# A change to a kernel

A Trainium2 kernel in raw Bass. Each change is traced through the code before it is run; then its result is given, and at the end why.

## The inputs

From the reference program:

~~~python
kernel_name = 'mk_conv_preact_d4_conv_nchw1024_r2_3c9fa2'
~~~

The reference program's inputs, by name, type and shape:

~~~text
x: float32 [8, 512, 32, 32]
L0_conv_conv_w: float32 [512, 537]
L0_conv_conv_b: float32 [512]
L1_conv_in_proj_w: float32 [1536, 512]
L1_conv_in_proj_b: float32 [1536]
L1_conv_dw_w: float32 [512, 1, 3]
L1_conv_dw_b: float32 [512]
L1_conv_dbc_w: float32 [34, 512]
L1_conv_dbc_b: float32 [34]
L1_conv_A_log: float32 [2, 8]
L1_conv_Dparam: float32 [2]
L1_conv_mobius: float32 [2, 4]
L1_conv_out_proj_w: float32 [512, 512]
L1_conv_out_proj_b: float32 [512]
L2_conv_weight: float32 [512, 512]
L2_conv_bias: float32 [512, 1]
L3_conv_weight: float32 [512, 512]
L3_conv_bias: float32 [512, 1]
~~~

## The kernel

This version passes the check below. Parts that the changes do not touch are left out, as marked.

~~~python
from contextlib import ExitStack
import numpy as np
import concourse.bass as bass
from concourse import mybir
F32, F16, I32 = mybir.dt.float32, mybir.dt.float16, mybir.dt.int32
ALU, ACT, AX = mybir.AluOpType, mybir.ActivationFunctionType, mybir.AxisListType
P = 128
B, C, H, W = 8, 512, 32, 32
N = H * W
KC = C // P
HALF = 512
NT = N // P
S, HEADS = 8, 2
DH = C // HEADS
J = 1 + 2 * S
ROW = DH + J
# ... lines 17 to 70 left out
    return at, np.concatenate(cols, axis=1)
def build(nc, d):
    at, packed = constants()
    with ExitStack() as ctx:
        def sb(name, shape, dt=F32):
            return ctx.enter_context(nc.sbuf_tensor(name, shape, dt))
        def sem(name):
            return ctx.enter_context(nc.semaphore(name))
# ... lines 79 to 89 left out
        ident, upto, after, same8, after8 = map(const, ("ident", "upto", "after", "same8", "after8"))
        X = (sb("x_even", [P, KC, N]), sb("x_odd", [P, KC, N]))
        buf_a = sb("buf_a", [P, KC * N])
        buf_b = sb("buf_b", [P, KC * N + 16])
        gate = sb("gate", [P, KC, N])
        res = sb("res", [P, KC, N])
# ... lines 96 to 109 left out
        corr = sb("corr", [P, 2 * HALF], F16)
        rank = sb("rank", [P, HEADS, NT], I32)
# ... lines 112 to 124 left out
        conv_out = res[:, 2:4, :]
        yscan = buf_b[:, 0:KC * N].rearrange("p (h c d) -> p h c d", h=HEADS, c=NT)
# ... lines 127 to 131 left out
        near_shifts = bass.AP(near.tensor, near.offset, [list(near.ap[0]), [2 * REACH + 1, NT], [W, 5], [1, 5]])
        factors = rows[:, NT * (PITCH + 2 * REACH + 1):NT * (PITCH + 2 * REACH + 1) + 2 * NT * TAPS] \
            .rearrange("p (a t k) -> p a t k", a=2, t=NT)
        corr_tok = work2[:, 3 * HALF:3 * HALF + NT * TAPS].rearrange("p (t k) -> p t k", t=NT)
# ... lines 136 to 138 left out
        def scratch(z):
            v = X[1 - z][:, :, :].rearrange("p k n -> p (k n)")
# ... lines 141 to 144 left out
        tmp = work2[:, 0:3 * HALF].rearrange("p (b n) -> p b n", b=3)
        diag_room = scan_tmp[:, NT * 96:NT * 96 + 2 * P].rearrange("p (b n) -> p b n", b=2)
        hst = work2[:, :].rearrange("p (c d) -> p c d", c=7)
        bdbc_sb = sb("bdbc_sb", [P, HEADS * J])
        ps = [ctx.enter_context(nc.psum_tensor(f"bank{i}", [P, HALF], F32)) for i in range(8)]
# ... lines 150 to 162 stand in the diff
        d_gram = nc.dram_tensor("d_gram", (NT, P, PITCH), F32, kind="Internal").ap()
        d_norm = nc.dram_tensor("d_norm", (1, N + 2 * REACH), F32, kind="Internal").ap()
        d_scan = [nc.dram_tensor(f"d_scan{h}", (N, ROW), F32, kind="Internal").ap() for h in range(HEADS)]
        d_score = nc.dram_tensor("d_score", (P, HEADS * NT), F32, kind="Internal").ap()
        d_y = [nc.dram_tensor(f"d_y{h}", (N, DH), F32, kind="Internal").ap() for h in range(HEADS)]
        B0, BIN, BCONV, BOUT, BL2, BL3, TAP, WMAX, SCL, INV = 0, 4, 16, 20, 24, 28, 32, 44, 48, 52
        WI = {"L0": 0, "in": 1, "L2": 2, "L3": 3}
        names = """w_in_L0 w_in_in w_in_L2 w_in_L3 w_hi_L0 w_hi_in w_hi_L2 w_hi_L3 w_lo_L0 w_lo_in w_lo_rest
            w_sc_in w_max w_maxc w_maxt w_maxr w_maxb w_scl w_corrz mob_in par_in cst_in score_out score_in0 score_in1 shift_in
            p_abcd p_sqrt p_count p_zero a_neg p_score p_rank a_in a_exp x_in x_out
            pad_zero pad_out gram_mm gram_d norm_t norm_max norm_pow norm_row norm_out norm_in norm_m gram_ev gram_pad
# ... lines 174 to 180 stand in the diff
        per = dict(x_in=16 * KC, x_out=16 * KC,
                   gram_mm=NT, gram_d=NT, norm_t=1, norm_max=2, norm_pow=2, norm_row=1, norm_out=16, norm_in=16, norm_m=2, gram_ev=NT,
                   gram_pad=5, gram_out0=16, gram_out1=16, gram_out2=16, gram_out3=16, gram_in=16 * NT, corr_msk=1, corr_t=2, corr_cp=2, corr_lo=2,
                   l0_done=8, l0_evac=8, l0_add_pool=4, l0_add_dve=4, in_done=24, in_evac=24, out_done=8, out_evac=8, out_add=8,
                   l2_done=8, l2_add=8, l3_done=8, l3_add=8,
                   conv_pad=1, conv_mac=3 * KC, conv_act=KC, tok_mm=KC, tok_ev=KC, dbc_mm=1, sp_z=2,
                   sp_dve=10, sp_act=2, row_ready=1, scattered0=16 * NT, scattered1=16 * NT, scanrows0=16, scanrows1=16,
# ... lines 188 to 194 stand in the diff
                    f"gn_bias{g}": 1, f"gn_hi{g}": KC, f"gn_norm{g}": KC, f"gn_split{g}": KC}
        CMP_STEPS = 3 * NT + 2 * NT - 2 + 1
        SCORES = 5 + 2 * 14
        def wait(eng, name, m, n):
            if n:
                eng.wait_ge(s[name], m * per[name] + n)
# ... lines 201 to 204 left out
                image(2 * j + 2, 0)
            image(B - 1, 1, True)
        def l0_added(eng, m, u):
            wait(eng, "l0_add_pool", m, (u + 2) // 2)
# ... lines 209 to 214 stand in the diff
            return (part,) + half_of(u)
        def is_first(m):
            return isinstance(m, int) and m == 0
# ... lines 218 to 220 left out
        spare = flat(X[1])
        stage = {"L0": spare[:, 0:KC * C], "L2": flat(res)[:, KC * C:2 * KC * C], "L3": buf_b[:, 0:KC * C]}
        in_stage = [flat(gate)[:, 0:3 * C], flat(gate)[:, 3 * C:6 * C], flat(res)[:, 0:3 * C], spare[:, 5 * C:8 * C]]
# ... lines 224 to 237 left out
        def _(eng):
# ... lines 239 to 244 left out
            eng.dma_start(bass.AP(d_norm.tensor, d_norm.offset, [[N + REACH, 2], [1, REACH]]), zero_pad).then_inc(s["pad_out"], 16)
# ... lines 246 to 249 left out
            for k in range(KC):
                eng.dma_start(X[0][:, k, :], d["x"][0, k * P:(k + 1) * P, :]).then_inc(s["x_in"], 16)
# ... lines 252 to 256 left out
            def correlation(m):
                wait(eng, "gram_pad", m, 5)
                def band_in(pair):
                    wait(eng, f"gram_out{pair}", m, 16)
                    for t in (2 * pair, 2 * pair + 1):
                        band = bass.AP(d_gram.tensor, d_gram.offset + t * P * PITCH, [[PITCH + 1, P], [W, 5], [1, 5]])
                        eng.dma_start(corr_tok[:, t, :].rearrange("p (r c) -> p r c", r=5), band).then_inc(s["gram_in"], 16)
                for pair in range(NT // 2):
                    wait(eng, "gram_ev", m, 2 * pair + 2)
# ... lines 266 to 273 left out
                around = bass.AP(d_norm.tensor, d_norm.offset, [[1, P], [P, NT], [1, 2 * REACH + 1]])
                eng.dma_start(near, around).then_inc(s["norm_in"], 16)
            def image(m, z, last=False):
                first = is_first(m)
                for h in range(HEADS):
# ... lines 279 to 286 stand in the diff
                        eng.dma_start(X[1 - z][:, k, :], d["x"][bass.ds(m + 1, 1), k * P:(k + 1) * P, :].rearrange("a p n -> (a p) n")).then_inc(s["x_in"], 16)
                    correlation(m + 1)
                for k in range(KC):
                    wait(eng, "l3_add", m, 2 * k + 2)
                    eng.dma_start(d["out"][bass.ds(m, 1), k * P:(k + 1) * P, :].rearrange("a p n -> (a p) n"), X[z][:, k, :]).then_inc(s["x_out"], 16)
# ... lines 292 to 297 left out
        def _(eng):
# ... lines 299 to 311 left out
            def norms(m):
                for half in range(2):
                    wait(eng, "norm_max", m, half + 1)
                    c = slice(half * NT // 2, (half + 1) * NT // 2)
                    eng.tensor_tensor(square[:, 1, c], square[:, 0, c], minus_half.broadcast_to([P, NT // 2]), ALU.pow).then_inc(s["norm_pow"], 1)
            def l0_adds(m, z):
                for u in range(0, 8, 2):
                    o, c = half_of(u)
                    wait(eng, "l0_evac", m, u + 1)
                    eng.tensor_tensor(X[z][:, o, c], X[z][:, o, c], tmp[:, u % 3, :], ALU.add).then_inc(s["l0_add_pool"], 1)
            def image(m, z, last=False):
# ... lines 323 to 332 left out
                for h in range(HEADS):
# ... lines 334 to 336 left out
                    for t in range(NT):
                        eng.indirect_dma_start(d_scan[h], bass.IndirectOffsetOnAxis(ap=rank[:, h, t:t + 1], axis=0),
                                               rows4[:, h, t, :], None).then_inc(s[f"scattered{h}"], 16)
                def diagonal(h):
                    wait(eng, "fac_8", m, 5 * h + 5)
                    wait(eng, "m_ev", m, 2 * h)
                    eng.tensor_tensor(diag.rearrange("p (c b t) -> p c b t", c=NT, t=T8),
                                      md8[:, :].rearrange("p (c t) -> p c t", c=NT).unsqueeze(2).broadcast_to([P, NT, 16, T8]),
# ... lines 345 to 363 stand in the diff
                if not last:
                    norms(m + 1)
                rstd(m, 3)
                if not last:
# ... lines 368 to 379 left out
        def _(eng):
# ... lines 381 to 409 left out
            def inv(name):
                return par[:, INV + WI[name]:INV + WI[name] + 1]
            def normalize(m, g, k, x):
# ... lines 413 to 420 stand in the diff
                act(normed[:, k % 2, :], x[:, k, :], ACT.Identity, bias=st[g][:, k, 5:6], scale=st[g][:, k, 4:5]).then_inc(s[f"gn_norm{g}"], 1)
            def late_weights():
                eng.wait_ge(s["w_scl"], 8)
# ... lines 424 to 430 left out
            def shifts_copy(m, half):
                wait(eng, "corr_t", m, half + 1)
                act(corr[0:96, half * HALF:(half + 1) * HALF], shift_ps[0:96, :], ACT.Copy).then_inc(s["corr_cp"], 1)
            def l0_evac(m, u):
                o, _ = half_of(u)
                wait(eng, "l0_done", m, u + 1)
                if u >= 3:
# ... lines 438 to 444 stand in the diff
                act(tmp[:, u % 3, :], ps[out_bank[u]][:, :], ACT.Silu, bias=par[:, BOUT + o:BOUT + o + 1]).then_inc(s["out_evac"], 1)
            def in_evac(m, q):
                part, o, c = in_unit_at(q)
# ... lines 448 to 450 left out
                else:
                    dst = (gate, res)[part - 1][:, o, c]
                col = BIN + (0, 8, 4)[part] + o
                act(dst, ps[in_bank[q]][:, :], ACT.Silu, bias=par[:, col:col + 1], scale=inv("in")).then_inc(s["in_evac"], 1)
                if part == 1:
                    wait(eng, "in_evac", m, q + 1)
                    act(dst, dst, ACT.Silu).then_inc(s["silu2"], 1)
# ... lines 458 to 460 left out
            def tok_evac(m, k):
                wait(eng, "tok_mm", m, k + 1)
                for half in range(2):
                    ins = act(rows4[:, k // 2, 4 * half:4 * half + 4, (k % 2) * P:(k % 2) * P + P],
                              ps[tok_banks[k % 2][half]][:, :].rearrange("p (t c) -> p t c", t=4), ACT.Copy)
                ins.then_inc(s["tok_ev"], 1)
            def image(m, z, last=False):
# ... lines 468 to 474 left out
                def filler(n):
                    for _ in range(n):
# ... lines 477 to 488 left out
                def scan_decays(h):
                    wait(eng, "fac_mm", m, 2 * h + 2)
                    act(gam[32 * h:32 * h + 8, :], ps[7][32 * h:32 * h + 8, 320:328], ACT.Exp,
                        scale=par[32 * h:32 * h + 8, 60:61]).then_inc(s["fac_gam"], 1)
                def scan_exp(h, n):
                    factor = (pfac, qfac, arg8[:, :, :].rearrange("p a s -> p (a s)"))[n]
                    wait(eng, "fac_arg", m, 3 * h + n + 1)
                    act(factor, factor, ACT.Exp).then_inc(s["fac_exp"], 1)
                def scan_factors(h):
                    for half in range(2):
                        wait(eng, "fac_tp", m, 4 * h + half + 1)
                        act(pT[:, half * HALF:(half + 1) * HALF], ps[3 + half][:, :], ACT.Copy,
                            scale=const("keep")[:, h:h + 1]).then_inc(s["fac_ptq"], 1)
                    for half in range(2):
                        wait(eng, "fac_tp", m, 4 * h + half + 3)
                        act(qT[:, half * HALF:(half + 1) * HALF], ps[5 + half][:, :], ACT.Copy).then_inc(s["fac_ptq"], 1)
                def scan_y(h, j):
                    wait(eng, "y_mm", m, 4 * h + j + 1)
                    act(yscan[:, h, 2 * j:2 * j + 2, :], ps[3 + j % 2][:, :].rearrange("p (c d) -> p c d", c=2),
                        ACT.Copy).then_inc(s["y_ev"], 1)
# ... lines 509 to 570 left out
        def _(eng):
            TT, TS, STT = eng.tensor_tensor, eng.tensor_scalar, eng.scalar_tensor_tensor
# ... lines 573 to 593 left out
            def score_steps(h):
# ... lines 595 to 597 left out
                return [
                    lambda: TS(nr, xs, a, b, ALU.mult, ALU.add),
                    lambda: TS(dr, xs, cc, dd, ALU.mult, ALU.add),
                    lambda: TS(di, ys, cc, None, ALU.mult),
                    lambda: TS(dr, dr, 1e-6, None, ALU.add),
                    lambda: STT(out, di, -1.3, dr, ALU.mult, ALU.add),
                    lambda: TT(nr, nr, out, ALU.mult),
                    lambda: STT(out, dr, 1.3, di, ALU.mult, ALU.add),
                    lambda: STT(out, ys, a, out, ALU.mult, ALU.mult),
                    lambda: TT(nr, nr, out, ALU.add),
                    lambda: TT(dr, dr, dr, ALU.mult),
                    lambda: TT(di, di, di, ALU.mult),
                    lambda: TT(dr, dr, di, ALU.add),
# ... lines 611 to 619 left out
            def maxima(name, views, col):
                eng.wait_ge(s["w_in_" + name], 16 * len(views) if name != "L0" else 16 * (KC + 3))
                for n, v in enumerate(views):
                    ins = eng.tensor_reduce(wmax[:, col + n:col + n + 1], v, AX.X, ALU.max, apply_absolute_value=True)
                    ins.then_inc(s["w_max"], 1)
            def scales(first, n, rnd):
                eng.wait_ge(s["w_maxt"], rnd + 1)
                eng.tensor_reduce(par[0:n, 62:63], ps[7][0:n, 0:P], AX.X, ALU.max).then_inc(s["w_maxr"], 1)
# ... lines 628 to 632 left out
                eng.tensor_copy(par[:, SCL + first:SCL + first + n], ps[7][:, 0:n]).then_inc(s["w_scl"], 1)
# ... lines 634 to 636 left out
                TS(invs, scl, float(14 << 23), float(-(13 << 23)), ALU.max, ALU.add).then_inc(s["w_scl"], 1)
                eng.wait_ge(s["w_scl"], 4 * rnd + 3)
                TS(scl, invs, -1.0, float(254 << 23), ALU.mult, ALU.add).then_inc(s["w_scl"], 1)
# ... lines 640 to 642 left out
                           ALU.mult, ALU.subtract)
            maxima("L0", [v for _, v in wchunks["L0"]] + [corr_stage], 0)
            eng.wait_ge(s["w_max"], 5)
            eng.tensor_reduce(par[:, 44:45], wmax[:, 0:5], AX.X, ALU.max).then_inc(s["w_maxc"], 1)
# ... lines 647 to 654 stand in the diff
                mean, second, sq = (st[g][:, :, j] for j in range(3))
                n = 0
                wait(eng, f"gn_raw{g}", m, 3 * KC)
                if g >= 2:
# ... lines 659 to 663 left out
                TT(second, second, sq, ALU.add).then_inc(s[f"gn_stat{g}"], 1)
            def variance(m, g):
                mean, second, sq, var = (st[g][:, :, j] for j in range(4))
                wait(eng, f"gn_sum{g}", m, 1)
# ... lines 668 to 671 left out
                STT(var, second, EPS, sq, ALU.add, ALU.subtract).then_inc(s[f"gn_var{g}"], 1)
                if g >= 2:
                    TT(mean, mean, shift[:, g - 2, :], ALU.add).then_inc(s[f"gn_var{g}"], 1)
# ... lines 675 to 683 left out
            def input_stats(m, z):
                wait(eng, "x_in", m, per["x_in"])
                for k in range(KC):
                    stats(m, 0, k, 0, X[z])
                    stats(m, 0, k, 1, X[z])
                    if k:
                        aggregate(m, 0, k - 1)
                aggregate(m, 0, KC - 1)
# ... lines 692 to 703 left out
            def late_scales():
# ... lines 705 to 708 left out
                eng.tensor_reduce(par[:, 44:47], wmax[:, 5:17].rearrange("p (w k) -> p w k", k=KC), AX.X, ALU.max).then_inc(s["w_maxc"], 1)
                scales(1, 3, 1)
            def late_lows():
# ... lines 712 to 716 left out
                TT(shift[:, 0, :], par[:, BL2:BL2 + KC], par[:, BL3:BL3 + KC], ALU.add).then_inc(s["shift_in"], 1)
# ... lines 718 to 723 left out
            def count_ranks(h):
# ... lines 725 to 732 left out
                for t in range(NT):
# ... lines 734 to 747 left out
                    STT(cmp_tile[:, 1, :], tile, own, cmp_tile[:, 0, :], ALU.is_lt, ALU.add).then_inc(s["p_count"], 1)
                    c += 1
                    eng.wait_ge(s["p_count"], c)
                    eng.tensor_reduce(counts[:, 2, q:q + 1], cmp_tile[:, 1, :], AX.X, ALU.add).then_inc(s["p_count"], 1)
# ... lines 752 to 754 left out
                eng.tensor_reduce(own, counts[:, :, NT * h:NT * h + NT].rearrange("p a q -> p q a"), AX.X, ALU.add).then_inc(s["p_count"], 1)
                assert c + 1 == CMP_STEPS * (h + 1)
                eng.wait_ge(s["p_count"], c + 1)
                eng.tensor_copy(rank[:, h, :], own).then_inc(s["p_rank"], 1)
            def gram_evac(m, t):
                a, z = (64 if t == 0 else 0), (WIN - 64 if t == NT - 1 else WIN)
                wait(eng, "gram_mm", m, (t | 1) + 1)
                eng.tensor_copy(gram[:, t, 2 + a:2 + z], gram_ps(t)[:, a:z]).then_inc(s["gram_ev"], 1)
            def diagonal_of(m, t):
                wait(eng, "gram_ev", m, t + 1)
                if t >= 2:
                    wait(eng, "gram_d", m, t - 1)
                eng.tensor_tensor_reduce(diag_room[:, t % 2, :], gram[:, t, 2 + 64:2 + 64 + P], ident, 1.0, 0.0,
                                         ALU.mult, ALU.add, square[:, 0, t:t + 1]).then_inc(s["gram_d"], 1)
            def largest(m, half):
                c = slice(half * NT // 2, (half + 1) * NT // 2)
                wait(eng, "gram_d", m, (half + 1) * NT // 2)
# ... lines 772 to 787 left out
            def corr_low(m, half):
                wait(eng, "corr_cp", m, half + 1)
                c = slice(half * HALF, (half + 1) * HALF)
                TT(corr[32:64, c], shift_ps[32:64, :], corr[32:64, c], ALU.subtract).then_inc(s["corr_lo"], 1)
            def l0_unit(m, z, u):
                o, c = half_of(u)
                if u % 2:
                    wait(eng, "l0_evac", m, u + 1)
                    TT(X[z][:, o, c], X[z][:, o, c], tmp[:, u % 3, :], ALU.add).then_inc(s["l0_add_dve"], 1)
                    stats(m, 1, o, 0, X[z])
                    wait(eng, "l0_add_dve", m, o + 1)
                    eng.nop(nofuse=True)
                    stats(m, 1, o, 1, X[z])
# ... lines 801 to 813 stand in the diff
                STT(X[z][:, o, c], ps[(l2_bank if stage == 2 else l3_bank)[u]][:, :], par[:, INV + stage:INV + stage + 1],
                    X[z][:, o, c], ALU.mult, ALU.add).then_inc(s[f"l{stage}_add"], 1)
            def l2_stats(m, z, u):
                wait(eng, "l2_add", m, u + 1)
                eng.nop(nofuse=True)
                stats(m, 3, u // 2, u % 2, X[z])
            def image(m, z, last=False):
                first = is_first(m)
                for k in range(KC):
# ... lines 823 to 828 left out
                    TS(dst, src[:, 1:N + 1], w[1], par[:, BCONV + k:BCONV + k + 1], ALU.mult, ALU.add).then_inc(s["conv_mac"], 1)
                    wait(eng, "conv_mac", m, 3 * k + 1)
                    STT(dst, src[:, 0:N], w[0], dst, ALU.mult, ALU.add).then_inc(s["conv_mac"], 1)
                    wait(eng, "conv_mac", m, 3 * k + 2)
                    STT(dst, src[:, 2:N + 2], w[2], dst, ALU.mult, ALU.add).then_inc(s["conv_mac"], 1)
                wait(eng, "dbc_mm", m, 1)
                dbc = rows4[:, :, :, DH:ROW]
                for h in range(HEADS):
                    ins = TT(rows4[:, h, :, DH:ROW], ps[0][:, 0:NT * HEADS * J].rearrange("p (t h j) -> p h t j", t=NT, h=HEADS)[:, h],
                             bdbc_sb[:, h * J:(h + 1) * J].unsqueeze(1).broadcast_to([P, NT, J]), ALU.add)
                    ins.then_inc(s["sp_z"], 1)
# ... lines 840 to 844 left out
                TS(v(5), v(4), 1.0, None, ALU.add).then_inc(s["sp_dve"], 1)
                wait(eng, "sp_dve", m, 2)
                TS(v(7), v(5), -1.0, None, ALU.add).then_inc(s["sp_dve"], 1)
# ... lines 848 to 851 left out
                TT(v(7), v(7), v(3), ALU.add).then_inc(s["sp_dve"], 1)
                TT(v(6), v(6), v(3), ALU.add).then_inc(s["sp_dve"], 1)
# ... lines 854 to 859 left out
                STT(pre, pre, 0.0, v(6), ALU.max, ALU.add).then_inc(s["sp_dve"], 1)
                wait(eng, "sp_dve", m, 10)
                for h in range(HEADS):
                    ins = TT(rows4[:, h, :, DH + 1:DH + 1 + S], rows4[:, h, :, DH + 1:DH + 1 + S],
                             rows4[:, h, :, DH].unsqueeze(2).broadcast_to([P, NT, S]), ALU.mult)
                ins.then_inc(s["row_ready"], 1)
# ... lines 866 to 869 left out
                    eng.wait_ge(s["x_out"], m * per["x_out"])
                scan_factors(m, 0, z)
                scan_masks(m, 1)
# ... lines 873 to 896 stand in the diff
                for u in range(8):
                    out_unit(m, z, u)
                    if u < 2 and not last:
# ... lines 900 to 909 stand in the diff
                    gram_evac(m + 1, 1)
                variance(m, 2)
                if not last:
# ... lines 913 to 915 left out
                for k in range(KC):
                    if not last:
# ... lines 918 to 920 left out
                if not last:
# ... lines 922 to 925 left out
                for u in range(8):
# ... lines 927 to 929 left out
                    if u > 2 and u % 2:
                        aggregate(m, 3, u // 2 - 1)
                    if u == 3 and not last:
                        norms_out(m + 1)
                    if u == 6 and not last:
                        corr_factors(m + 1)
                l2_stats(m, z, 7)
                aggregate(m, 3, KC - 1)
                moments(m, 3)
                if not last:
# ... lines 940 to 942 left out
                if not last:
# ... lines 944 to 946 left out
                if not last:
# ... lines 948 to 950 left out
                if not last:
                    l0_unit(m + 1, 1 - z, 2)
                split(m, 3, 3)
                if not last:
                    for u in range(3, 8):
                        l0_unit(m + 1, 1 - z, u)
                        if u % 2:
                            aggregate(m + 1, 1, u // 2 - 1)
                    aggregate(m + 1, 1, KC - 1)
# ... lines 960 to 975 left out
            def scan_masks(m, h):
                dt, _, cst_c = scan_columns(h)
                wait(eng, f"scanrows{h}", m, 16)
                wait(eng, "fac_mm", m, 2 * h)
# ... lines 980 to 982 left out
                TT(mv[:, 0], dtg, left.unsqueeze(1).broadcast_to([P, NT, G]), ALU.mult).then_inc(s["fac_mv"], 1)
                TT(mv[:, 1], dtg, right.unsqueeze(1).broadcast_to([P, NT, G]), ALU.mult).then_inc(s["fac_mv"], 1)
                TT(mv8[:, :, :], dt.unsqueeze(2).broadcast_to([P, NT, T8]),
                   const("within8").unsqueeze(1).broadcast_to([P, NT, T8]), ALU.mult).then_inc(s["fac_mv"], 1)
                TT(mvc[:, :, :, :], cst_c.unsqueeze(2).broadcast_to([P, NT, T8, S]),
                   const("eq8").unsqueeze(1).unsqueeze(3).broadcast_to([P, NT, T8, S]), ALU.mult).then_inc(s["fac_mv"], 1)
            def scan_factors(m, h, z):
                _, wgt, cst_c = scan_columns(h)
                pfac, qfac, _, _ = scratch(z)
                a = amat[:, h, :].unsqueeze(1)
                wait(eng, "fac_mm", m, 2 * h + 2)
                wait(eng, "fac_gam", m, h + 1)
                wait(eng, "dh_mm", m, 4 * h)
                wait(eng, "fac_tp", m, 4 * h)
                def exponents(n):
                    dst, lo, cols = ((pfac, 0, P), (qfac, P, P), (arg8[:, :, :].rearrange("p a s -> p (a s)"), 2 * P, 64))[n]
                    TT(dst.rearrange("p (c s) -> p c s", s=S), ps[7][:, lo:lo + cols].unsqueeze(2).broadcast_to([P, cols, S]),
                       a.broadcast_to([P, cols, S]), ALU.mult).then_inc(s["fac_arg"], 1)
# ... lines 1001 to 1004 left out
                wait(eng, "fac_exp", m, 3 * h + 1)
                TT(p4, p4, wgt.unsqueeze(2).broadcast_to([P, NT, G, S]), ALU.mult).then_inc(s["fac_pq"], 1)
                wait(eng, "fac_exp", m, 3 * h + 2)
                TT(q4, q4, cst_c.unsqueeze(2).broadcast_to([P, NT, G, S]), ALU.mult).then_inc(s["fac_pq"], 1)
                wait(eng, "fac_exp", m, 3 * h + 3)
                a8 = arg8[:, :, :].rearrange("p (c t) s -> p c t s", c=NT)
                TT(arg8[:, :, :], ps[0][:, :].rearrange("p (a s) -> p a s", s=S), arg8[:, :, :], ALU.mult).then_inc(s["fac_8"], 1)
                wait(eng, "fac_8", m, 5 * h + 1)
                TT(a8, a8, wgt.unsqueeze(2).broadcast_to([P, NT, T8, S]), ALU.mult).then_inc(s["fac_8"], 1)
                wait(eng, "fac_8", m, 5 * h + 2)
                wait(eng, "fac_diag", m, h)
                eng.tensor_reduce(md8[:, :], arg8[:, :, :], AX.X, ALU.add).then_inc(s["fac_8"], 1)
                wait(eng, "fac_8", m, 5 * h + 3)
                m8 = md8[:, :].rearrange("p (c t) -> p c t", c=NT)
                TT(m8, m8, const("within8").unsqueeze(1).broadcast_to([P, NT, T8]), ALU.mult).then_inc(s["fac_8"], 1)
                wait(eng, "fac_8", m, 5 * h + 4)
                TT(m8, m8, deq8[:, h, :].unsqueeze(1).broadcast_to([P, NT, T8]), ALU.add).then_inc(s["fac_8"], 1)
            def scan_states(m, h):
                hp = slice(32 * h, 32 * h + 8)
                for c in range(NT - 1):
                    wait(eng, "dh_mm", m, 4 * h + c // 2 + 1)
                    inc = ps[dh_bank(c)][hp, (c % 2) * DH:(c % 2 + 1) * DH]
                    if c == 0:
                        eng.tensor_copy(hst[hp, 0, :], inc).then_inc(s["h_st"], 1)
                    else:
                        wait(eng, "h_st", m, 7 * h + c)
                        STT(hst[hp, c, :], hst[hp, c - 1, :], gam[hp, c:c + 1], inc, ALU.mult, ALU.add).then_inc(s["h_st"], 1)
                wait(eng, "fac_diag", m, h + 1)
                for half in range(2):
                    wait(eng, "mm_m", m, 2 * h + half + 1)
                    c = slice(half * HALF, (half + 1) * HALF)
                    TT(mmat[:, c], ps[3 + half][:, :], diag[:, c], ALU.add).then_inc(s["m_ev"], 1)
# ... lines 1037 to 1052 left out
            for u in range(8):
                l0_unit(0, 0, u)
                if u > 2 and u % 2:
                    aggregate(0, 1, u // 2 - 1)
            aggregate(0, 1, KC - 1)
# ... lines 1058 to 1064 left out
        def _(eng):
# ... lines 1066 to 1068 left out
            def exchange(rnd, n):
                eng.wait_ge(s["w_maxc"], rnd + 1)
                eng.transpose(ps[7][0:n, 0:P], par[:, WMAX:WMAX + n], ident).then_inc(s["w_maxt"], 1)
                eng.wait_ge(s["w_maxr"], 2 * rnd + 2)
                mm(ps[7][:, 0:n], const("ones")[0:n, :], par[0:n, WMAX:WMAX + n], True, True).then_inc(s["w_maxb"], 1)
            exchange(0, 1)
            eng.wait_ge(s["w_scl"], 1)
            def gn_sum(m, g):
                wait(eng, f"gn_stat{g}", m, per[f"gn_stat{g}"])
                mm(gn_ps[g], const("group_mean"), st[g][:, :, 0:2], True, True).then_inc(s[f"gn_sum{g}"], 1)
            def passes(wname, col, g, k, c, bank, start, stop):
                oc = slice(col * P, (col + 1) * P)
                his, los = gn_hi_of[g], gn_lo_of[g]
                a = ((w_hi[wname], his), (w_hi[wname], los), (w_lo[wname], his))
# ... lines 1083 to 1091 stand in the diff
                        for n, (l, r) in enumerate(((a_hi, a_hi), (a_hi, a_lo), (a_lo, a_hi))):
                            ins = mm(gram_ps(t)[:, a:z], l[:, k, tok], r[:, k, win], k == 0 and n == 0, k == KC - 1 and n == 2)
                    ins.then_inc(s["gram_mm"], 1)
                    if t == 3 and between:
                        between()
# ... lines 1097 to 1099 left out
            def shifts_to_rows(m, half):
                if half == 0:
                    wait(eng, "gram_ev", m, NT)
# ... lines 1103 to 1106 left out
                for t in range(4):
                    ins = eng.transpose(shift_ps[0:96, t * P:(t + 1) * P],
                                        corr3[:, 4 * half + t].rearrange("p a k -> p (a k)"), ident)
                ins.then_inc(s["corr_t"], 1)
            def l0_main(u):
                o, c = half_of(u)
                for k in range(KC):
                    passes("L0", o, 0, k, c, l0_bank[u], k == 0, False)
            def l0_corr(m, u):
                o, c = half_of(u)
                wait(eng, "corr_lo", m, u % 2 + 1)
                mm(ps[l0_bank[u]][:, :], w_corr[0:96, o * P:(o + 1) * P], corr[0:96, c], False, True).then_inc(s["l0_done"], 1)
            def layer(m, stage, bank_ready, after_second=None, after_fifth=None):
                banks = (l2_bank, l3_bank)[stage - 2]
                for k in range(KC):
                    wait(eng, f"gn_split{stage}", m, k + 1)
                    for u in range(4):
                        o, c = half_of(u)
                        if k == 0:
                            bank_ready(u)
                        ins = passes(f"L{stage}", o, stage, k, c, banks[u], k == 0, k == KC - 1)
                        if k == KC - 1:
                            ins.then_inc(s[f"l{stage}_done"], 1)
                    if after_second and k == 1:
                        after_second()
                for u in range(4, 8):
                    o, c = half_of(u)
                    bank_ready(u)
                    for k in range(KC):
                        ins = passes(f"L{stage}", o, stage, k, c, banks[u], k == 0, k == KC - 1)
                    ins.then_inc(s[f"l{stage}_done"], 1)
                    if after_fifth and u == 4:
                        after_fifth()
            def image(m, z, last=False):
                first = is_first(m)
                pfac, qfac, pT, qT = scratch(z)
                def in_unit(q, ready=lambda k: None):
# ... lines 1144 to 1152 left out
                    for k in range(KC):
                        ready(k)
                        ins = passes("in", (0, 2, 1)[part] * KC + o, 1, k, c, in_bank[q], k == 0, k == KC - 1)
                    ins.then_inc(s["in_done"], 1)
# ... lines 1157 to 1165 left out
                def tokens(k):
# ... lines 1167 to 1175 left out
                    for t in range(NT):
                        lhsT = conv_out[:, k % 2, t * P:(t + 1) * P]
                        ins = mm(ps[0][:, t * HEADS * J:(t + 1) * HEADS * J], lhsT, w_dbc[:, k, :],
                                 k == 0 and t == 0, k == KC - 1)
                        if k == KC - 1 and t == NT - 1:
                            ins.then_inc(s["dbc_mm"], 1)
                    for t in range(NT):
                        ins = eng.transpose(ps[tok_banks[k % 2][t // 4]][:, (t % 4) * P:(t % 4 + 1) * P],
                                            conv_out[:, k % 2, t * P:(t + 1) * P], ident)
                    ins.then_inc(s["tok_mm"], 1)
# ... lines 1186 to 1188 left out
                def scan_sums(h):
                    wait(eng, "fac_mv", m, 4 * h + 4)
# ... lines 1191 to 1200 left out
                    mm(b7[0:40, 320:328], const("ones")[:, 0:40], r[:, :, DH], True, True).then_inc(s["fac_mm"], 1)
                    if h == 0:
                        wait(eng, "sp_z", m, 2)
                    else:
                        wait(eng, "fac_8", m, 1)
                    mm(ps[0][:, :].rearrange("p (c t s) -> p c t s", c=NT, t=T8).rearrange("p c t s -> p (c t s)"), same8,
                       mvc[:, :, :, :].rearrange("p c t s -> p (c t s)"), True, True).then_inc(s["fac_mm"], 1)
                def scan_inner(h):
# ... lines 1209 to 1211 left out
                    else:
                        wait(eng, "y_ev", m, 4)
                        wait(eng, "h_st", m, 7)
                    for a, f in enumerate((pfac, qfac)):
                        wait(eng, "fac_pq", m, 2 * h + a + 1)
                        for c in range(NT):
                            ins = eng.transpose(ps[3 + 2 * a + c // 4][:, (c % 4) * P:(c % 4 + 1) * P],
                                                f[:, c * P:(c + 1) * P], ident)
                            if c % 4 == 3:
                                ins.then_inc(s["fac_tp"], 1)
                    for half in range(2):
                        wait(eng, "fac_ptq", m, 4 * h + (3 if half == 0 else 4))
                        for c in range(4 * half, 4 * half + 4):
                            ins = mm(ps[3 + half][:, (c % 4) * P:(c % 4 + 1) * P], pT[:, c * P:(c + 1) * P],
                                     qT[:, c * P:(c + 1) * P], True, True)
                        ins.then_inc(s["mm_m"], 1)
                    far = FAR_GROUP[h] * S
                    for c in range(NT - 1):
                        if c >= 4 and c % 2 == 0:
                            wait(eng, "h_st", m, 7 * h + c - 2)
                        ins = mm(ps[dh_bank(c)][32 * h:32 * h + 8, (c % 2) * DH:(c % 2 + 1) * DH],
                                 pfac[:, c * P + far:c * P + far + S], r[:, c, 0:DH], True, True)
                        if c % 2 == 1 or c == NT - 2:
                            ins.then_inc(s["dh_mm"], 1)
                def scan_y(h):
                    r = rows4[:, h]
                    far = FAR_GROUP[h] * S
                    for c in range(NT):
                        j = c // 2
                        wait(eng, "m_ev", m, 2 * h + 2)
                        if j >= 2:
                            wait(eng, "y_ev", m, 4 * h + j - 1)
                        out = ps[3 + j % 2][:, (c % 2) * DH:(c % 2 + 1) * DH]
                        ins = mm(out, mmat[:, c * P:(c + 1) * P], r[:, c, 0:DH], True, c == 0)
                        if c > 0:
                            wait(eng, "h_st", m, 7 * h + c)
                            ins = mm(out, qT[far:far + S, c * P:(c + 1) * P], hst[far:far + S, c - 1, :], False, True)
                        if c % 2 == 1:
                            ins.then_inc(s["y_mm"], 1)
# ... lines 1251 to 1253 left out
                scan_sums(1)
                filler(1)
                scan_y(0)
# ... lines 1257 to 1319 stand in the diff
                    eng.wait_ge(s["w_lo_rest"], 2 * KC)
                layer(m, 2, l2_bank_ready, after_fifth=None if last else lambda: norm_rows(m + 1))
                if last:
                    gn_sum(m, 3)
                else:
# ... lines 1325 to 1327 left out
                    gn_sum(m, 3)
# ... lines 1329 to 1343 left out
                def l3_bank_ready(u):
                    if last:
                        wait(eng, "l2_add", m, (5, 6, 7, 8, 3, 4, 0, 0)[u])
                    elif u < 6:
# ... lines 1348 to 1350 left out
                layer(m, 3, l3_bank_ready, after_second=None if last else lambda: gn_sum(m + 1, 1))
            gn_sum(0, 0)
            gram_of(0)
            eng.wait_ge(s["w_lo_L0"], KC + 1)
            l0_main(0)
            wait(eng, "gram_ev", 0, 2)
# ... lines 1357 to 1360 left out
            wait(eng, "gram_ev", 0, 4)
            l0_main(2)
            wait(eng, "gram_ev", 0, 6)
# ... lines 1364 to 1377 left out
def kernel(**inputs):
# ... lines 1379 to 1381 left out
    _, packed = constants()
# ... lines 1383 to 1411 left out
~~~

## The check

Each version is built for the chip and then run in the instruction-level simulator with its race detector on. The run must end, and the outputs must be finite and agree with the reference within bounds. A version can fail by a data race, a semaphore race, a deadlock, NaN or inf, wrong values, a read of memory that it has not written, or a refusal by the build. The simulator fills memory that was never written with NaN and refuses most reads of bytes that still belong to an earlier tile.

## Change 1, to the kernel above

~~~diff
--- before.py
+++ after.py
@@ -150,13 +150,13 @@
         gn_ps = [ps[7][:, 2 * KC * g:2 * KC * (g + 1)].rearrange("p (k a) -> p k a", k=KC) for g in range(4)]
         norm_ps = ps[7][0:NT, P:2 * P]
         shift_ps = ps[6]
-        gram_bank = (1, 2, 5, 6)
+        gram_bank = (5, 6, 1, 2)
         gram_ps = lambda t: ps[gram_bank[t // 2]][:, (t % 2) * WIN:(t % 2 + 1) * WIN]
         tok_banks = ((4, 5), (6, 3))
-        yt_banks = ((3, 4), (5, 6), (3, 4), (3, 4))
+        yt_bank = ((3, 4), (5, 6), (3, 3), (4, 4))
         dh_bank = lambda c: 5 + (c // 2) % 2
-        in_bank = (3, 4, 0, 1, 2, 3, 1, 2) + (1, 2) * 7 + (1, 3)
-        out_bank = (0, 1, 2, 5, 6, 3, 4, 0)
+        in_bank = (3, 4, 0, 1, 2, 3, 1, 2) + (1, 2) * 7 + (1, 4)
+        out_bank = (0, 1, 2, 5, 6, 0, 1, 2)
         l2_bank = (3, 4, 0, 1, 2, 5, 3, 4)
         l0_bank = (0, 1, 2, 5, 3, 4, 0, 1)
         l3_bank = (2, 5, 3, 4, 0, 1, 2, 5)
@@ -174,7 +174,7 @@
             gram_out0 gram_out1 gram_out2 gram_out3 gram_in corr_msk corr_t corr_cp corr_lo
             l0_done l0_evac l0_add_pool l0_add_dve in_done in_evac out_done out_evac out_add l2_done l2_add l3_done l3_add
             conv_pad conv_mac conv_act tok_mm tok_ev dbc_mm sp_z sp_dve sp_act row_ready scattered0 scattered1 scanrows0 scanrows1
-            fac_mv fac_mm fac_arg fac_exp fac_gam fac_pq fac_8 fac_diag fac_tp fac_ptq mm_m m_ev dh_mm h_st y_mm y_ev y_out0 y_out1 y_in0 y_in1
+            fac_mv fac_mm fac_arg fac_exp fac_gam fac_pq fac_8 fac_diag fac_tp fac_ptq mm_m m_ev dh_mm h_st y_mm y_ev y_out0 y_out1 y_in00 y_in01 y_in10 y_in11
             yt_mm y_gate y_res silu2 half_in""".split()
         gn_names = [f"gn_{what}{g}" for g in range(4) for what in ("raw", "stat", "sum", "var", "rstd", "bias", "hi", "norm", "split")]
         s = {n: sem(n) for n in names + gn_names}
@@ -188,7 +188,7 @@
                    fac_mv=8, fac_mm=2 * HEADS, fac_arg=3 * HEADS, fac_exp=3 * HEADS, fac_gam=HEADS, fac_pq=2 * HEADS,
                    fac_8=5 * HEADS, fac_diag=HEADS, fac_tp=4 * HEADS, fac_ptq=4 * HEADS, mm_m=2 * HEADS,
                    m_ev=2 * HEADS, dh_mm=4 * HEADS, h_st=7 * HEADS, y_mm=4 * HEADS, y_ev=4 * HEADS,
-                   y_out0=16, y_out1=16, y_in0=16 * NT, y_in1=16 * NT, yt_mm=KC, y_gate=2 * KC, y_res=2 * KC, silu2=8)
+                   y_out0=64, y_out1=64, y_in00=8 * NT, y_in01=8 * NT, y_in10=8 * NT, y_in11=8 * NT, yt_mm=2 * KC, y_gate=2 * KC, y_res=2 * KC, silu2=8)
         for g in range(4):
             offset = 1 if g >= 2 else 0
             per |= {f"gn_raw{g}": 3 * KC, f"gn_stat{g}": 2 + offset, f"gn_sum{g}": 1, f"gn_var{g}": 3 + offset, f"gn_rstd{g}": 1,
@@ -209,6 +209,9 @@
             wait(eng, "l0_add_dve", m, (u + 1) // 2)
         def half_of(u):
             o, half = divmod(u, 2)
+            return o, slice(half * HALF, (half + 1) * HALF)
+        def out_unit_of(u):
+            half, o = divmod(u, KC)
             return o, slice(half * HALF, (half + 1) * HALF)
         def in_unit_at(q):
             part, u = divmod(q, 8)
@@ -279,8 +282,10 @@
                     wait(eng, f"scattered{h}", m, 16 * NT)
                     eng.dma_start(rows4[:, h], d_scan[h].rearrange("(c p) r -> p c r", p=P)).then_inc(s[f"scanrows{h}"], 16)
                 for h in range(HEADS):
-                    wait(eng, "y_ev", m, 4 * (h + 1))
-                    eng.dma_start(d_y[h].rearrange("(c p) r -> p c r", p=P), yscan[:, h]).then_inc(s[f"y_out{h}"], 16)
+                    for j in range(4):
+                        wait(eng, "y_ev", m, 4 * h + j + 1)
+                        eng.dma_start(d_y[h].rearrange("(c p) r -> p c r", p=P)[:, 2 * j:2 * j + 2, :],
+                                      yscan[:, h, 2 * j:2 * j + 2, :]).then_inc(s[f"y_out{h}"], 16)
                 if not last:
                     wait(eng, "y_mm", m, 4 * HEADS)
                     for k in range(KC):
@@ -345,19 +350,19 @@
                                       const("block16").unsqueeze(1).unsqueeze(3).broadcast_to([P, NT, 16, T8]),
                                       ALU.mult).then_inc(s["fac_diag"], 1)
                 def gather(h):
-                    wait(eng, f"y_out{h}", m, 16)
+                    wait(eng, f"y_out{h}", m, 64)
                     wait(eng, "y_mm", m, 4 * (h + 1))
                     eng.nop(nofuse=True)
                     for t in range(NT):
                         eng.indirect_dma_start(ytok[h][:, t, :], None, d_y[h],
-                                               bass.IndirectOffsetOnAxis(ap=rank[:, h, t:t + 1], axis=0)).then_inc(s[f"y_in{h}"], 16)
+                                               bass.IndirectOffsetOnAxis(ap=rank[:, h, t:t + 1], axis=0)).then_inc(s[f"y_in{h}{2 * t // NT}"], 16)
                 diagonal(0)
                 diagonal(1)
                 gather(0)
                 gather(1)
                 if not last:
                     rstd(m + 1, 0)
-                    wait(eng, "yt_mm", m, KC)
+                    wait(eng, "yt_mm", m, 2 * KC)
                     eng.nop(nofuse=True)
                     pads(m + 1)
                 rstd(m, 2)
@@ -413,8 +418,8 @@
                 if k == 0:
                     wait(eng, f"gn_bias{g}", m, 1)
                 if k == 0 and g == 2:
-                    wait(eng, "y_out0", m, 16)
-                    wait(eng, "y_out1", m, 16)
+                    wait(eng, "y_out0", m, 64)
+                    wait(eng, "y_out1", m, 64)
                 act(gn_hi_of[g][:, k, :], x[:, k, :], ACT.Identity, bias=st[g][:, k, 5:6], scale=st[g][:, k, 4:5]).then_inc(s[f"gn_hi{g}"], 1)
                 if k >= 2:
                     wait(eng, f"gn_split{g}", m, k - 1)
@@ -438,7 +443,7 @@
                     l0_added(eng, m, u - 3)
                 act(tmp[:, u % 3, :], ps[l0_bank[u]][:, :], ACT.Relu, bias=par[:, B0 + o:B0 + o + 1], scale=inv("L0")).then_inc(s["l0_evac"], 1)
             def out_evac(m, u):
-                o, _ = half_of(u)
+                o, _ = out_unit_of(u)
                 wait(eng, "out_done", m, u + 1)
                 if u >= 3:
                     wait(eng, "out_add", m, u - 2)
@@ -647,8 +652,8 @@
             scales(0, 1, 0)
             def stats(m, g, k, half, x):
                 eng.bn_stats(bn[g][:, k, half, :], x[:, k, half * HALF:(half + 1) * HALF]).then_inc(s[f"gn_raw{g}"], 1)
-            def aggregate(m, g, k):
-                wait(eng, f"gn_raw{g}", m, 3 * k + 2)
+            def aggregate(m, g, k, raw=None):
+                wait(eng, f"gn_raw{g}", m, 3 * k + 2 if raw is None else raw)
                 eng.nop(nofuse=True)
                 eng.bn_aggr(st[g][:, k, 0:2], bn[g][:, k, :, :]).then_inc(s[f"gn_raw{g}"], 1)
             def moments(m, g):
@@ -801,13 +806,13 @@
                 else:
                     wait(eng, "l0_add_pool", m, o + 1)
             def out_unit(m, z, u):
-                o, c = half_of(u)
+                o, c = out_unit_of(u)
                 wait(eng, "out_evac", m, u + 1)
                 STT(X[z][:, o, c], tmp[:, u % 3, :], shift[:, 0, o:o + 1], X[z][:, o, c], ALU.add, ALU.add).then_inc(s["out_add"], 1)
             def out_stats(m, z, u):
                 wait(eng, "out_add", m, u + 1)
                 eng.nop(nofuse=True)
-                stats(m, 2, u // 2, u % 2, X[z])
+                stats(m, 2, u % KC, u // KC, X[z])
             def add_unit(m, z, u, stage):
                 o, c = half_of(u)
                 wait(eng, f"l{stage}_done", m, u + 1)
@@ -873,24 +878,28 @@
                 scan_states(m, 0)
                 scan_factors(m, 1, z)
                 scan_states(m, 1)
-                def gated(k):
-                    wait(eng, "yt_mm", m, k + 1)
+                def gated(n, k, half):
+                    wait(eng, "yt_mm", m, n + 1)
                     wait(eng, "silu2", m, 8)
                     wait(eng, "in_evac", m, 16 + 2 * k + 2)
-                    for half in range(2):
-                        c = slice(half * HALF, (half + 1) * HALF)
-                        TT(gate[:, k, c], ps[yt_banks[k][half]][:, :], gate[:, k, c], ALU.mult).then_inc(s["y_gate"], 1)
-                        wait(eng, "y_gate", m, 2 * k + half + 1)
-                        TT(gate[:, k, c], gate[:, k, c], res[:, k, c], ALU.add).then_inc(s["y_res"], 1)
-                gated(0)
-                gated(1)
+                    c = slice(half * HALF, (half + 1) * HALF)
+                    TT(gate[:, k, c], ps[yt_bank[k][half]][:, :], gate[:, k, c], ALU.mult).then_inc(s["y_gate"], 1)
+                    wait(eng, "y_gate", m, n + 1)
+                    TT(gate[:, k, c], gate[:, k, c], res[:, k, c], ALU.add).then_inc(s["y_res"], 1)
+                gated(0, 0, 0)
+                gated(1, 0, 1)
+                gated(2, 1, 0)
+                gated(3, 1, 1)
+                gated(4, 2, 0)
+                gated(5, 3, 0)
                 if not last:
                     input_stats(m + 1, 1 - z)
-                gated(2)
+                gated(6, 2, 1)
                 if not last:
                     variance(m + 1, 0)
+                gated(7, 3, 1)
+                if not last:
                     bias(m + 1, 0)
-                gated(3)
                 if not last:
                     split(m + 1, 0, 0)
                     split(m + 1, 0, 1)
@@ -900,10 +909,11 @@
                         split(m + 1, 0, 2 + u)
                     if u:
                         out_stats(m, z, u - 1)
-                    if u > 2 and u % 2:
-                        aggregate(m, 2, u // 2 - 1)
+                    if u > KC + 1:
+                        aggregate(m, 2, u - KC - 2, u)
                 out_stats(m, z, 7)
-                aggregate(m, 2, KC - 1)
+                aggregate(m, 2, KC - 2, 2 * KC)
+                aggregate(m, 2, KC - 1, 2 * KC + KC - 1)
                 moments(m, 2)
                 if not last:
                     gram_evac(m + 1, 0)
@@ -1083,9 +1093,11 @@
                 for n, (w, v) in enumerate(a):
                     ins = mm(ps[bank][:, :], w[:, k, oc], v[:, k, c], start and n == 0, stop and n == 2)
                 return ins
-            def gram_of(m, between=None):
+            def gram_of(m, between=None, bank_ready=lambda t: None):
                 wait(eng, "gn_split0", m, KC)
                 for t in range(NT):
+                    if t % 2 == 0:
+                        bank_ready(t)
                     a, z = (64 if t == 0 else 0), (WIN - 64 if t == NT - 1 else WIN)
                     tok, win = slice(t * P, (t + 1) * P), slice(t * P - 64 + a, t * P - 64 + z)
                     for k in range(KC):
@@ -1257,63 +1269,74 @@
                 scan_inner(1)
                 filler(2)
                 scan_y(1)
-                def y_chunk(k):
-                    if k == 0:
+                def y_chunk(k, half):
+                    if k == 0 and half == 0:
                         wait(eng, "y_ev", m, 4 * HEADS)
                         wait(eng, "h_st", m, 7 * HEADS)
-                    if k % 2 == 0:
-                        wait(eng, f"y_in{k // 2}", m, 16 * NT)
+                    wait(eng, f"y_in{k // 2}{half}", m, 8 * NT)
                     if k >= 2:
-                        wait(eng, "y_gate", m, (2, 6)[k - 2])
-                    for t in range(NT):
-                        ins = eng.transpose(ps[yt_banks[k][t // 4]][:, (t % 4) * P:(t % 4 + 1) * P],
+                        wait(eng, "y_gate", m, (1, 2, 5, 6)[2 * half + k - 2])
+                    for t in range(4 * half, 4 * half + 4):
+                        ins = eng.transpose(ps[yt_bank[k][half]][:, (t % 4) * P:(t % 4 + 1) * P],
                                             ytok[k // 2][:, t, (k % 2) * P:(k % 2 + 1) * P], ident)
                     ins.then_inc(s["yt_mm"], 1)
                 def out_part(u, k):
-                    o, c = half_of(u)
+                    o, c = out_unit_of(u)
                     return mm(ps[out_bank[u]][:, :], w_out[:, k, o * P:(o + 1) * P], gate[:, k, c], k == 0, k == KC - 1)
                 if first:
                     eng.wait_ge(s["par_in"], 16 * 10)
-                y_chunk(0)
-                y_chunk(1)
+                for k in (0, 1):
+                    y_chunk(k, 0)
+                    y_chunk(k, 1)
                 wait(eng, "in_evac", m, 23)
                 for k in (0, 1):
-                    wait(eng, "y_res", m, 2 * k + 2)
+                    wait(eng, "y_res", m, 2 * k + 1)
                     for u in range(3):
                         out_part(u, k)
-                for u in (3, 4):
-                    out_part(u, 0)
-                    out_part(u, 1)
+                out_part(3, 0)
+                out_part(3, 1)
+                wait(eng, "y_res", m, 4)
+                out_part(4, 0)
                 filler(1)
+                out_part(4, 1)
+                y_chunk(2, 0)
                 wait(eng, "in_evac", m, 24)
-                y_chunk(2)
+                y_chunk(3, 0)
+                wait(eng, "y_res", m, 5)
+                out_part(0, 2)
+                out_part(1, 2)
+                wait(eng, "y_res", m, 6)
+                for u in range(4):
+                    if u >= 2:
+                        out_part(u, 2)
+                    out_part(u, 3).then_inc(s["out_done"], 1)
+                    if u < 2:
+                        y_chunk(2 + u, 1)
                 if not last:
                     gn_sum(m + 1, 0)
-                wait(eng, "y_res", m, 6)
-                for u in range(5):
-                    out_part(u, 2)
-                    if u == 0:
-                        y_chunk(3)
+                wait(eng, "y_res", m, 7)
+                out_part(4, 2)
                 wait(eng, "y_res", m, 8)
-                for u in range(5):
-                    out_part(u, 3).then_inc(s["out_done"], 1)
+                out_part(4, 3).then_inc(s["out_done"], 1)
                 for u in range(5, 8):
-                    if u == 7:
-                        wait(eng, "out_evac", m, 1)
+                    wait(eng, "out_evac", m, u - 4)
                     for k in range(KC):
                         ins = out_part(u, k)
                     ins.then_inc(s["out_done"], 1)
                 if last:
                     gn_sum(m, 2)
                 else:
-                    wait(eng, "out_evac", m, 5)
-                    gram_of(m + 1, lambda: gn_sum(m, 2))
+                    gram_of(m + 1, lambda: gn_sum(m, 2), lambda t: wait(eng, "out_evac", m, (4, 5, 7, 8)[t // 2]))
                 def l2_bank_ready(u):
-                    if u < 3:
-                        wait(eng, "out_evac", m, 6 + u)
+                    if u < 2:
+                        wait(eng, "y_gate", m, 2 * KC)
+                    elif u == 2:
+                        wait(eng, "out_evac", m, 6)
                     elif u < 6:
-                        if not last:
-                            wait(eng, "gram_ev", m + 1, 2 * (u - 2))
+                        if last:
+                            wait(eng, "out_evac", m, (7, 8, 4)[u - 3])
+                        else:
+                            wait(eng, "gram_ev", m + 1, (6, 8, 2)[u - 3])
                     else:
                         wait(eng, "l2_add", m, u - 5)
                 if first:
~~~

### Trace

1. Hunks in order.
 - `gram_bank` becomes (5,6,1,2). `yt_banks` becomes `yt_bank` ((3,4),(5,6),(3,3),(4,4)). The last `in_bank` goes 3 to 4. `out_bank` becomes (0,1,2,5,6,0,1,2).
 - Semaphores `y_in0/1` split into `y_in00..11`. `per`: y_out 64, y_inXX 8*NT=64, `yt_mm` 8.
 - New `out_unit_of` (half-major).
 - SP: each `d_y` store becomes four. Pool: gather waits 64 and increments the split semaphores; pads wait for `yt_mm` 8.
 - ACT: `y_out` waits of 64; `out_evac` uses the new unit order.
 - DVE: `aggregate(raw)`, `out_unit`, `out_stats`, `gated(n,k,half)`, new order.
 - PE: `gram_of(bank_ready)`, `y_chunk(k,half)`, new out sequence, `l2_bank_ready`.

2. Semaphores. The printed names and the 36 gn names come to about 149, under the 256 of a NeuronCore. The gather index `2 * t // NT` is 0 for t=0..3 and 1 for t=4..7, so each semaphore receives 4*16=64 = `8 * NT`. PE waits for the full 64, so no partial count is relied on. `y_out{h}` receives 4*16=64, and every printed wait asks for 64. Closed by equal totals.

3. Stores of y. Store j waits `y_ev` 4h+j+1 and reads chunks 2j and 2j+1, which `scan_y(h, j)` on ACT wrote before that increment. Could image m+1's store overwrite `d_y` while image m gathers? `y_ev` of m+1 follows PE matmuls that come after PE's `y_in` waits of m. Ordered.

4. yt order. PE: (0,0) bank 3, (0,1) 4, (1,0) 5, (1,1) 6, (2,0) 3, (3,0) 4, (2,1) 3, (3,1) 4. The DVE calls n=0..7 carry the same pairs. Reuse waits on `y_gate`: (2,0) waits 1 (n=0 read bank 3), (3,0) waits 2, (2,1) waits 5 (n=4), (3,1) waits 6 (n=5). Each names the last reader of its bank.

5. Filler q=23 now uses bank 4. Is n=1's read of bank 4 over? `wait(eng, "y_res", m, 4)` stands before `filler(1)`, so n=0..3 are done. `y_chunk(3, 0)` overwrites bank 4 only after `in_evac` 24. The hidden bank waits of `in_unit` are not needed for this.

6. Out matmuls. Units 0..3 are half 0. k=0 waits `y_res` 1 (n=0) and k=1 waits 3 (n=2), which also frees bank 5 for unit 3. Unit 4 (half 1, bank 6) follows `y_res` 4. k=2 half 0 waits 5, k=3 half 0 waits 6, k=2 half 1 waits 7, k=3 half 1 waits 8. Units 5, 6, 7 reuse banks 0, 1, 2 after `out_evac` 1, 2, 3. Done increments occur in order 0..7. All match.

7. Deadlock around `gn_sum(m + 1, 0)`? DVE runs gated 0..5, input_stats, gated(6), variance. gated(6) needs `yt_mm` 7, issued before `gn_sum`. PE's `y_res` 8 wait needs gated(7), which follows variance, whose `gn_sum0` is already issued. No cycle.

8. Statistics. At u=6 six stats are issued and `aggregate(0, raw=6)` needs stats 0 and 4. At u=7 `aggregate(1, raw=7)` needs stat 5, increment 6. `aggregate(2, raw=8)` needs stat 6, increment 8. `aggregate(3, raw=11)` covers stat 7, increment 9. The total is 12 = 3*KC. Correct.

9. Steady-state gram. t=0 bank 5 waits `out_evac` 4 (unit 3), t=2 bank 6 waits 5, t=4 bank 1 waits 7 (unit 6), t=6 bank 2 waits 8. `gn_sum(m, 2)` after t=3 needs all of DVE's out stats, which need no later PE work. L2: u=0,1 banks 3,4 wait `y_gate` 8; u=2 bank 0 waits `out_evac` 6; u=3 bank 1 waits `gram_ev` 6 (t=4,5); u=4 bank 2 waits 8; u=5 bank 5 waits 2. In the last image the waits 7, 8, 4 are right as well. The new map is respected here.

10. Image 0's prologue also uses `gram_bank`, and no hunk touches it:
 `gram_of(0)`, `l0_main(0)`, `wait(eng, "gram_ev", 0, 2)`, four hidden lines, `wait(eng, "gram_ev", 0, 4)`, `l0_main(2)`, `wait(eng, "gram_ev", 0, 6)`.
 `l0_bank` is (0,1,2,5,...). Under the old map `gram_ev` 2, 4, 6 freed banks 1, 2, 5, exactly the banks of L0 units 1, 2, 3. Under the new map they free banks 5, 6, 1. Bank 2 holds t=6,7 and is free only at `gram_ev` 8.

11. So `l0_main(2)` issues `passes("L0", ...)` with start into `ps[2]` on a wait of 4, which does not cover DVE's `eng.tensor_copy(gram[:, t, 2 + a:2 + z], gram_ps(t)[:, a:z])` for t=6 and 7, the reads of bank 2. `gram_of(0)` issued all eight windows earlier, so only the DVE reads could remain outstanding, and nothing printed orders them before this write. If unit 1 sits in the hidden lines, it meets the same problem in bank 1 (needs 6, has 2).

12. Might something else order it? `w_lo_L0` is waited before `l0_main(0)`; its producer and place relative to `gram_evac` are left out. Lines 1357 to 1360 might hold a wait that implies all evacuations, such as a late weight exchange. The staged waits 4 and 6 would be redundant in the passing code if such an order existed. `l0_main(0)` lasts twelve 512-column matmuls, so timing may hide wrong data, but that duration is no ordering. The Trainium skill's PSUM page has a TensorE write and a VectorE read of one bank and quadrant raise a collision, and asks for a semaphore guard by bank.

13. Weighing. The steady-state rewrite is consistent in banks, counts and order. The likely fault is the untouched prologue: an L0 unit there overwrites gram windows guarded by waits that fit the old `gram_bank`. Finite wrong values could follow if the overwrite wins, but the unordered PE write against the DVE read comes first. The forecast is a data race on PSUM banks 1 and 2 in image 0, with some doubt left by the hidden lines.

Verdict before the run: it fails with a data race (chance of passing: 23 in 100).

### Result

The version failed with a data race.

~~~text
PsumBankConflict: PSUM bank conflict (core 0): PE WRITE(bank1) and the earlier DVE READ(bank1) both use PSUM bank 1, partitions 0-31, and nothing orders them: the earlier instruction is DVE instruction #90 and engine PE is only synchronized with DVE instructions through #77.
Prior Instruction I-2553 : DVE TensorCopy wait:S[gram_mm]>=6 out=[dt.float32@rows_set+1302:[[4368, 128], [1, 256]]] in=[dt.float32@bank1_set+256:[[512, 128], [1, 256]]]  update:S[gram_ev]++1
Current Instruction I-5358 :  PE Matmult wait:S[gram_ev]>=2 out=[dt.float32@bank1_set:[[512, 128], [1, 512]]] in=[dt.float16@buf_a_set+512:[[8192, 128], [1, 512]], dt.float16@w0_hi_set:[[2048, 128], [1, 128]]] start_tensor_calc=True stop_tensor_calc=False tile_size=(128, 128) tile_position=(0, 0) 
~~~

## Trying a fix

Steps 10 and 11 found this fault. The PE `Matmult` waiting `S[gram_ev]>=2` writes bank 1, likely for hidden unit 1; the DVE copy waiting `S[gram_mm]>=6` still reads it. The prologue needs image 0's old window banks; later images keep `(5, 6, 1, 2)`.

~~~diff
--- before.py
+++ after.py
@@ -152,5 +152,5 @@
         shift_ps = ps[6]
         gram_bank = (5, 6, 1, 2)
-        gram_ps = lambda t: ps[gram_bank[t // 2]][:, (t % 2) * WIN:(t % 2 + 1) * WIN]
+        gram_ps = lambda t, m=None: ps[((1, 2, 5, 6) if is_first(m) else gram_bank)[t // 2]][:, (t % 2) * WIN:(t % 2 + 1) * WIN]
         tok_banks = ((4, 5), (6, 3))
         yt_bank = ((3, 4), (5, 6), (3, 3), (4, 4))
@@ -765,5 +765,5 @@
                 a, z = (64 if t == 0 else 0), (WIN - 64 if t == NT - 1 else WIN)
                 wait(eng, "gram_mm", m, (t | 1) + 1)
-                eng.tensor_copy(gram[:, t, 2 + a:2 + z], gram_ps(t)[:, a:z]).then_inc(s["gram_ev"], 1)
+                eng.tensor_copy(gram[:, t, 2 + a:2 + z], gram_ps(t, m)[:, a:z]).then_inc(s["gram_ev"], 1)
             def diagonal_of(m, t):
                 wait(eng, "gram_ev", m, t + 1)
@@ -1103,5 +1103,5 @@
                     for k in range(KC):
                         for n, (l, r) in enumerate(((a_hi, a_hi), (a_hi, a_lo), (a_lo, a_hi))):
-                            ins = mm(gram_ps(t)[:, a:z], l[:, k, tok], r[:, k, win], k == 0 and n == 0, k == KC - 1 and n == 2)
+                            ins = mm(gram_ps(t, m)[:, a:z], l[:, k, tok], r[:, k, win], k == 0 and n == 0, k == KC - 1 and n == 2)
                     ins.then_inc(s["gram_mm"], 1)
                     if t == 3 and between:
~~~

For image 0 the waits 2, 4 and 6 again free banks 1, 2 and 5 before L0 units 1 to 3, without moving a wait and so without a new deadlock there. Writer and reader choose the same map through `is_first(m)`. Later images keep the changed map. The remaining risk is a second fault in the rewritten image body, or a left-out line that rests on the old order; a pass is more likely than not. Chance of passing: 76 in 100.

The patched version passed the check.

The pass confirms that image 0's window banks were the fault reported. The patched version was not run on a chip.

The patch cures it: `gram_of` and `gram_evac` share one choice of bank, and the waits keep their counts. It gives up the new map in image 0 alone. "The prologue needs" is too strong: waits of 6 and 8 could guard banks 1 and 2. The forecast's unit 3 is a guess at left-out lines.

## Why change 1 failed

The deciding rule comes from the PSUM page: a TensorE write and a VectorE read of one bank and quadrant need an order between them, and a wait supplies it only if its count covers the last evacuation of that bank.

Before the change the prologue's waits did so, because `gram_bank` and `l0_bank` listed banks 1, 2 and 5 in the same order.

A run on a chip can go wrong: the PSUM page reports an error and wrong read data for overlapping accesses, and a matmul landing first would overwrite window 5. Not run there.

The trace in hindsight. Steps 10 and 11 decided it by comparing the untouched prologue waits with the new map. Unit 1's place in the left-out lines was conditional there; the message confirms its wait of 2. It also ends step 12's doubt that a hidden wait might order all evacuations, at least for this pair.

The bank 2 case, `l0_main(2)` behind `gram_ev` 4 where that wait alone would need 8, was not reported. The patched version lacks this mismatch, since image 0's t=2,3 are back in bank 2.

Step 8 is false in "stat 7, increment 9": stats 0 to 5 are 1 to 6, aggregate 0 is 7, stat 6 is 8, aggregate 1 is 9, stat 7 is 10. The wait of 11 still covers it. Step 4's "Each names the last reader of its bank" is false for `y_chunk(3, 0)`: ACT's evacuation of input unit 23 reads bank 4 after n=1, and step 5's `in_evac` 24 covers that read.

To carry over. When a tuple that maps tiles to PSUM banks is permuted, recompute every wait count that stood for "this bank is free" under the old order, including prologue code outside the diff that uses the same tuple.
